# A change to a kernel

A Trainium2 kernel in raw Bass. Each change is traced through the code before it is run; then its result is given, and at the end why.

## The inputs

From the reference program:

~~~python
kernel_name = 'mk_seq_postln_d4_jaxref_r8_6b11e8'
~~~

The reference program's inputs, by name, type and shape:

~~~text
L0_attn_x: float32 [4, 512, 128]
L0_attn_time_decay: float32 [128, 1]
L0_attn_time_first: float32 [128, 1]
L0_attn_time_mix: float32 [1, 1, 128]
L0_attn_Wk: float32 [128, 128]
L0_attn_Wv: float32 [128, 128]
L0_attn_Wr: float32 [128, 128]
L0_attn_Wo: float32 [128, 128]
L0_ffn_W: float32 [8, 128, 128]
L0_ffn_b: float32 [8, 128]
L0_ffn_logits: float32 [8]
L0_ffn_u: float32 [8]
L1_attn_Wq: float32 [8, 8]
L1_attn_Wk: float32 [8, 8]
L1_attn_Wv: float32 [8, 8]
L1_attn_W_out: float32 [128, 128]
L1_attn_b_out: float32 [128]
L1_ffn_gate_w: float32 [8, 128]
L1_ffn_gate_b: float32 [8]
L1_ffn_w1: float32 [8, 128, 176]
L1_ffn_b1: float32 [8, 176]
L1_ffn_w3: float32 [8, 128, 176]
L1_ffn_b3: float32 [8, 176]
L1_ffn_w2: float32 [8, 176, 128]
L1_ffn_b2: float32 [8, 128]
L1_ffn_sw1: float32 [128, 176]
L1_ffn_sb1: float32 [176]
L1_ffn_sw3: float32 [128, 176]
L1_ffn_sb3: float32 [176]
L1_ffn_sw2: float32 [176, 128]
L1_ffn_sb2: float32 [128]
L2_attn_wq: float32 [128, 128]
L2_attn_wk: float32 [128, 128]
L2_attn_wv: float32 [128, 128]
L2_attn_wo: float32 [128, 128]
L2_ffn_ln1_w: float32 [128]
L2_ffn_ln2_w: float32 [128]
L2_ffn_wqkv: float32 [192, 128]
L2_ffn_wo: float32 [128, 128]
L2_ffn_gate_w: float32 [8, 128]
L2_ffn_w13: float32 [8, 512, 128]
L2_ffn_w2: float32 [8, 128, 256]
L3_attn_Wq: float32 [128, 128]
L3_attn_bq: float32 [128]
L3_attn_Wk: float32 [128, 32]
L3_attn_bk: float32 [32]
L3_attn_Wv: float32 [128, 32]
L3_attn_bv: float32 [32]
L3_attn_Wo: float32 [128, 128]
L3_attn_bo: float32 [128]
L3_attn_slopes: float32 [16]
L3_ffn_ln1_g: float32 [128]
L3_ffn_ln1_b: float32 [128]
L3_ffn_w1: float32 [512, 128]
L3_ffn_b1: float32 [512]
L3_ffn_ln2_g: float32 [512]
L3_ffn_ln2_b: float32 [512]
L3_ffn_w2: float32 [128, 512]
L3_ffn_b2: float32 [128]
~~~

## The kernel

This version passes the check below. Parts that the changes do not touch are left out, as marked.

~~~python
from contextlib import ExitStack
import numpy as np
import concourse.bass as bass
from concourse import mybir
F32 = mybir.dt.float32
BF16 = mybir.dt.bfloat16
ALU = mybir.AluOpType
ACT = mybir.ActivationFunctionType
AX_X = mybir.AxisListType.X
AX_XY = mybir.AxisListType.XY
P = 128
NB = 4
T = 512
NT = T // P
H = 16
HD = P // H
GH = 4
NG = H // GH
PARTS = 3
# ... lines 20 to 23 left out
E = 8
NGATE = 9
MASKED = -1.0e30
LN_EPS = 1e-5
(L0_MIX, L0_LINEAR, L1_ATTN, L1_MOE, L2_ATTN, L2_GQA, L2_MOE, L3_ATTN, L3_FFN) = range(9)
LAST = L3_FFN
# ... lines 30 to 32 left out
SUM_AT, NORM_AT, XT_AT, XT_OUT_AT = 2, 4, 6, 6
NORM_BASE = [sum(NB * len(NORMS[q]) for q in range(p)) for p in range(9)]
LAYERS = [
    dict(phase=L1_ATTN, kv=H, scale=P ** -0.5, causal=False, rope=None, alibi=False),
    dict(phase=L2_ATTN, kv=H, scale=HD ** -0.5, causal=True, rope=0, alibi=False),
    dict(phase=L2_GQA, kv=NG, scale=HD ** -0.5, causal=True, rope=1, alibi=False),
    dict(phase=L3_ATTN, kv=NG, scale=1.0, causal=True, rope=None, alibi=True),
]
PREP_USES = [5 if c["rope"] is not None else 3 for c in LAYERS]
PREP_BASE = [sum(NB * n for n in PREP_USES[:i]) for i in range(4)]
CHAINS = [(0,), (1, 2), (3,)]
# ... lines 44 to 46 left out
S_ITEMS = [[(NT - 1 - t, js) for t, js in _CAUSAL] if c["causal"] else _WHOLE for c in LAYERS]
NI = [len(x) for x in S_ITEMS]
ITEM_BASE = [sum(NB * NG * n for n in NI[:i]) for i in range(4)]
# ... lines 50 to 57 left out
def neighbours(L, b, g):
    chain = next(c for c in CHAINS if L in c)
    at = chain.index(L)
    before = chain[at - 1] if at else None
    after = chain[at + 1] if at + 1 < len(chain) else None
    is_first, is_last = isinstance(b, int) and b == 0, isinstance(b, int) and b == NB - 1
    last_block = None if is_first and before is None else (before, NB - 1) if is_first else (L, b - 1)
    next_block = None if is_last and after is None else (after, 0) if is_last else (L, b + 1)
# ... lines 66 to 72 stand in the diff
ACT_START = {L1_MOE: {10: ["q0"], 11: ["q1"], 12: ["v", "k0", "k1"]}, L2_MOE: {8: ["q"], 9: ["k"], 11: ["q1"], 12: ["k1"]}}
PE_PREP = {True: {0: 0, 1: 1, 3: 2, 4: 3, 6: 4}, False: {0: 0, 2: 1, 4: 2}}
DVE_PREP = {True: {1: 0, 2: 1, 4: 2, 5: 3}, False: {5: 2}}
ACT_PREP = {True: {0: ["xts"], 4: ["q0"], 6: ["q1"], 7: ["v", "k0"], 9: ["k1"]},
# ... lines 77 to 83 stand in the diff
for _n, _w in [("l0_k", P), ("l0_v", P), ("l0_r", P), ("l0_o", P), ("l1_out", P),
               ("l2_q", P), ("l2_qs", P), ("l2_k", P), ("l2_ks", P), ("l2_v", P), ("l2_o", P),
               ("g_q", P), ("g_qs", P), ("g_k", 32), ("g_ks", 32), ("g_v", 32), ("g_o", P),
               ("l3_q", P), ("l3_k", 32), ("l3_v", 32), ("l3_o", P), ("l1_gate", E), ("l2_gate", E)]:
# ... lines 88 to 102 left out
def post_index(p, b):
    return b * 2 + p if p <= L0_LINEAR else b + NB * p
def norm_index(p, b):
    return b * 2 + p if p <= L0_LINEAR else b * len(NORMS[p]) + NORM_BASE[p]
def for_blocks(eng, body):
    body(0)
    with eng.Fori(1, NB) as b:
        body(b)
# ... lines 111 to 115 left out
def is_first(b):
    return isinstance(b, int) and b == 0
def is_last(b):
    return isinstance(b, int) and b == NB - 1
# ... lines 120 to 125 stand in the diff
    eng.wait_ge(sem, count)
def build(nc, d):
    ctx = ExitStack()
    with ctx:
        def sb(name, shape, dt=F32):
            return ctx.enter_context(nc.sbuf_tensor(name, shape, dt))
        def sem(name):
            return ctx.enter_context(nc.semaphore(name))
        bank = [ctx.enter_context(nc.psum_tensor(f"bank{i}", [P, T], F32)) for i in range(8)]
        X = sb("X", [P, NB * T])
# ... lines 136 to 138 left out
        XT = sb("XT", [P, NB * T])
# ... lines 140 to 143 left out
        ident = sb("ident", [P, P])
        identb = sb("identb", [P, P], BF16)
# ... lines 146 to 155 left out
        RWT = sb("RWT", [P, NB * T], BF16)
        RW9 = sb("RW9", [NGATE, NB * T])
# ... lines 158 to 162 left out
        PQ = sb("PQ", [P, PARTS, T], BF16)
        PK = sb("PK", [P, PARTS, T], BF16)
        QF = sb("QF", [P, T])
        KF = sb("KF", [P, T])
# ... lines 167 to 172 left out
        PT = [sb(f"PT{i}", [P, GH, T]) for i in range(2)]
        M = [sb(f"M{i}", [P, NT * GH]) for i in range(2)]
        MR = sb("MR", [P, NT * GH])
        MS = [sb(f"MS{i}", [P, NT, PARTS, GH], BF16) for i in range(2)]
        MSB = [sb(f"MSB{i}", [PARTS * GH, T], BF16) for i in range(2)]
        OT = sb("OT", [P, T])
        OR = sb("OR", [P, NT * GH])
        AO = sb("AO", [P, NT, P])
        AOT = sb("AOT", [P, T])
# ... lines 182 to 195 left out
        GL = sb("GL", [P, NB * NT, E])
        GE = sb("GE", [P, NB * NT, E])
        GB = sb("GB", [P, NB * NT, E])
        GR = sb("GR", [P, NB * NT, E])
        GO = sb("GO", [P, NB * NT, E])
        GM = sb("GM", [P, NB * NT])
        GW = sb("GW", [P, NB * NT, NGATE])
        GWR = sb("GWR", [P, NB * NT, NGATE])
        GWP = sb("GWP", [P, NB * NT, PARTS, NGATE], BF16)
        rev = sb("rev", [P, E])
# ... lines 206 to 213 stand in the diff
        HG = PT[0]
        HT2 = PT[1]
        FST = sb("FST", [P, NT, 6])
# ... lines 217 to 227 left out
        y_ready, y_added, var_ready, rstd_ready, normed, x_saved, xt_ready, xt_evac, out_done = (sem(n) for n in (
# ... lines 229 to 233 left out
        (proj_ready, prep_evac, parts_ready, parts_stored, v_placed, s_ready, max_done, m_split, mt_ready, m_evac,
         st_ready, exp_done, pv_done, o_evac, ot_ready, o_normed, ao_ready, ao_evac, xts_ready, alibi_rows) = (sem(n) for n in (
# ... lines 236 to 241 left out
        stack_landed = [sem(f"dma_stack{g}") for g in range(NG)]
# ... lines 243 to 251 left out
        def wc(name):
            return WC[:, W_COLS[name][0]:W_COLS[name][1]]
        def cc(name, i=0, rows=P):
            return CC[0:rows, C_COLS[name][0] + i:C_COLS[name][0] + i + 1]
        def rc(name):
            return RC[:, R_COLS[name][0]:R_COLS[name][1]]
        def blk(t, b):
            return t[:, b * T:(b + 1) * T] if isinstance(b, int) else t[:, bass.ds(b * T, T)]
# ... lines 260 to 265 left out
        def attn_weights(L):
            return [(WQKV1[:, 0, :], None, WQKV1[:, 1, :], None, WQKV1[:, 2, :], wc("l1_out")),
                    (wc("l2_q"), wc("l2_qs"), wc("l2_k"), wc("l2_ks"), wc("l2_v"), wc("l2_o")),
                    (wc("g_q"), wc("g_qs"), wc("g_k"), wc("g_ks"), wc("g_v"), wc("g_o")),
                    (wc("l3_q"), None, wc("l3_k"), None, wc("l3_v"), wc("l3_o"))][L]
# ... lines 271 to 276 left out
        def item(L, b, g, i=0):
            return (b * NG + g) * NI[L] + (ITEM_BASE[L] + i)
        def sequence(L, unit, Fori):
            for g in range(NG):
                unit(L, 0, g)
            with Fori(1, NB - 1) as b:
                for g in range(NG):
# ... lines 284 to 293 stand in the diff
            return any(L == c[-1] for c in CHAINS)
        def q_from(L, t):
            return t * P if LAYERS[L]["causal"] else 0
        def k_to(L, t):
            return (t + 1) * P if LAYERS[L]["causal"] else T
# ... lines 299 to 301 left out
        def _(sp):
# ... lines 303 to 309 left out
            sp.dma_start(ident[:, :], d["ident"]).then_inc(ld_x, 16)
# ... lines 311 to 314 left out
            sp.dma_start(identb[:, :], d["identb"]).then_inc(ld_1, 16)
# ... lines 316 to 363 left out
            def attention_sp(L):
# ... lines 365 to 377 left out
                def unit(L, b, g):
                    prev, follow, ahead, prep, end = neighbours(L, b, g)
# ... lines 380 to 403 left out
        def _(pool):
# ... lines 405 to 415 left out
            def shifted(b):
# ... lines 417 to 420 left out
                g.tensor_tensor(XM0, xs, cols0[:, 0:1].to_broadcast([P, T]), ALU.mult).then_inc(xm0_ready, 1)
# ... lines 422 to 428 left out
            g.memset(RWT[:, :], 0.0).then_inc(pool_const, 1)
            pool.drain()
            def rstd(idx, eps):
                wait(var_ready, idx + 1)
# ... lines 433 to 448 stand in the diff
                    if p == L0_MIX:
                        wait(sel_ready, 1)
                    bias = NEXT_BIAS[p]()
                    g.tensor_tensor(tiles(blk(X, b)), N1[:, :, :], bias.rearrange("p (a b) -> p a b", a=1).to_broadcast([P, NT, P]),
                                    ALU.add).then_inc(x_saved, 1)
                else:
# ... lines 455 to 460 stand in the diff
                        pool.wait_ge(ld_x, 48)
                    shifted(b + 1)
                if not is_first(b):
                    post(L0_MIX, b - 1)
                    post(L0_LINEAR, b - 1)
            for_inner_blocks(pool, layer0_pool)
            def prep_pool(L, b):
# ... lines 468 to 472 left out
                for i, (f, parts, n) in enumerate(((QF, PQ, P), (KF, PK, nk))):
                    x = "qk"[i]
                    if rope:
                        wait(prep_evac, base + 2 * i + 2)
                        g.tensor_tensor(f[0:n, :], RA[0:n, i, :], RB[0:n, i, :], ALU.add).then_inc(rotated, 1)
# ... lines 478 to 481 left out
                    g.tensor_tensor(RA[0:n, i, :], f[0:n, :], parts[0:n, 0, :], ALU.subtract).then_inc(rest_ready, 1)
                    wait(cast_done, B * 4 + 1 + CASTS[rope].index(x + "1"))
                    pool.drain()
                    g.tensor_tensor(parts[0:n, 2, :], RA[0:n, i, :], parts[0:n, 1, :], ALU.subtract).then_inc(parts_ready, 1)
            def place_v(L, b, gg):
                c = LAYERS[L]
                n = GH if c["kv"] == H else 1
                wait(prep_evac, (b + 1) * PREP_USES[L] + PREP_BASE[L])
                wait(pv_done, (U(L, b, gg) - 3) * NT)
# ... lines 491 to 493 left out
            def shift(L, b, gg):
                m = M[gg % 2][:, :].rearrange("p (t j) -> p t j", j=GH)
                r = MR[:, :].rearrange("p (t j) -> p t j", j=GH)
                to = MS[gg % 2]
                wait(max_done, item(L, b, gg, NI[L]))
                wait(mt_ready, U(L, b, gg) - 1)
# ... lines 500 to 505 left out
                g.tensor_tensor(to[:, :, 2, :], r, to[:, :, 1, :], ALU.subtract).then_inc(m_split, 1)
# ... lines 507 to 510 left out
            def attention_pool(L):
# ... lines 512 to 515 left out
                def unit(L, b, gg):
                    prev, follow, ahead, prep, end = neighbours(L, b, gg)
                    if gg == 0:
                        place_v(L, b, 3)
# ... lines 520 to 526 stand in the diff
                    if gg == 3 and ahead:
                        place_v(ahead[0], ahead[1], 2)
# ... lines 529 to 536 stand in the diff
                        wait(gt_evac, b * 2 + 2)
                        wait(y_ready, b + NB * p)
# ... lines 539 to 544 stand in the diff
            start_pool(0)
            post(L0_MIX, NB - 1)
            post(L0_LINEAR, NB - 1)
            attention_pool(0)
            moe_pool(L1_MOE)
            attention_pool(1)
# ... lines 551 to 556 stand in the diff
                wait(fv_ready, b + 1)
                g.tensor_scalar(FVE[:, :], FMS[:, :], LN_EPS, 1.0, ALU.add, ALU.mult)
                pool.drain()
                g.tensor_tensor(FRSTD[:, :], FVE[:, :], neg_half[:, :], ALU.pow).then_inc(fr_ready, 1)
            for_blocks(pool, ffn_pool)
            post(LAST, NB - 1)
        @block.scalar
        def _(act):
            a = nc.scalar
# ... lines 566 to 572 stand in the diff
                    i = a.activation(dst, src, ACT.Copy, scale=cc("ln2_w"))
                elif p == L3_ATTN:
                    i = a.activation(dst, src, ACT.Identity, scale=cc("f_ln1_g"), bias=cc("f_ln1_b"))
                else:
                    i = a.activation(dst, src, ACT.Copy)
                i.then_inc(xt_evac, 1)
# ... lines 579 to 582 left out
            a.activation(cols0[:, 3:4], cc("first"), ACT.Exp).then_inc(c0a, 1)
# ... lines 584 to 590 left out
            def layer0_act(b):
                act.wait_ge(km_ready, b + 1)
                a.activation(KE, KM, ACT.Exp).then_inc(ke_ready, 1)
# ... lines 594 to 599 left out
            def prep_act(L, b, what):
# ... lines 601 to 606 left out
                f, parts, n = ((QF, PQ, P), (KF, PK, nk))[i]
# ... lines 608 to 641 left out
            def o_out(L, u, g):
                act.wait_ge(pv_done, (u + 1) * NT)
                a.activation(OT[:, :], bank[4][:, :], ACT.Copy).then_inc(o_evac, 1)
            def ao_out(L, b):
                B = b + NB * L
                act.wait_ge(ao_ready, B + 1)
                at_least(act, y_ready, b + NB * LAYERS[L]["phase"])
                a.activation(AOT[:, :], bank[6][:, :], ACT.Copy).then_inc(ao_evac, 1)
            def attention_act(L):
# ... lines 651 to 655 left out
                def unit(L, b, g):
                    u = U(L, b, g)
                    prev, follow, ahead, prep, end = neighbours(L, b, g)
                    for i, (kt, js) in enumerate(ST_ITEMS[L]):
# ... lines 660 to 663 left out
                        a.activation(PT[kt % 2][:, js[0]:js[-1] + 1, q0:T],
                                     tiles(bank[st_bank(L, g, i)][:, 0:w * len(js)], len(js)), ACT.Exp,
                                     scale=c["scale"]).then_inc(exp_done, 1)
                        if prep:
                            for what in places[LAYERS[prep[0]]["rope"] is not None].get(i, ()):
                                prep_act(*prep, what)
                        if prev and i == O_OUT_AT:
                            o_out(L, u - 1, g - 1)
                        if follow and i == SHIFT_T_AT + 1:
# ... lines 673 to 694 stand in the diff
                    for c in range(n):
                        act.wait_ge(ab_ready, k0 + c + 1)
                        at_least(act, u_ready, k0 + c + 1 - back(p, c, 2))
                        if p == L1_MOE:
                            a.activation(A1[c % 2], bank[c % 2][:, :], ACT.Identity, bias=cc("m_b1", c)).then_inc(a_evac, 1)
                            act.wait_ge(u_ready, k0 + c + 1)
                            at_least(act, h_ready, k0 + c + 1 - back(p, c, 2))
# ... lines 702 to 708 stand in the diff
                                prep_act(AFTER[p], 0, what)
                for_inner_blocks(act, body)
                xt_out(p, NB - 1)
# ... lines 712 to 721 left out
            def ffn_out(b):
                for c in range(4):
                    act.wait_ge(ft_ready, b * 4 + c + 1)
                    if c == 0:
# ... lines 726 to 731 stand in the diff
                if not is_first(b):
                    ffn_out(b - 1)
# ... lines 734 to 740 stand in the diff
            v = nc.vector
            def stats(src):
                for i in range(NT):
                    v.bn_stats(ST[:, i, :], src[:, i, :])
# ... lines 745 to 748 left out
            def norm(kind, src, dst, idx, first):
# ... lines 750 to 752 left out
                else:
                    v.tensor_tensor(MS2[:, :], MV[:, :, 0], MV[:, :, 0], ALU.mult)
                    dve.drain()
                    v.tensor_tensor(MS2[:, :], MS2[:, :], MV[:, :, 1], ALU.add).then_inc(var_ready, 1)
# ... lines 757 to 764 left out
            def post_sum(p, b):
                pi = post_index(p, b)
                dve.wait_ge(y_ready, pi + 1)
                before = NB * LAST if p == LAST else pi
                if p != L0_MIX or isinstance(b, int):
                    at_least(dve, x_saved, before)
                    at_least(dve, xt_ready, before)
                if p == LAST:
                    at_least(dve, out_done, b * 16)
                if p == L2_MOE:
                    v.tensor_tensor(YB[:, :, :], tiles(Y[:, :]), tiles(blk(X1, b)), ALU.add).then_inc(y_added, 1)
                    dve.drain()
                    v.tensor_tensor(YB[:, :, :], YB[:, :, :], tiles(blk(X, b)), ALU.add)
                else:
                    v.tensor_tensor(YB[:, :, :], tiles(Y[:, :]), tiles(blk(X, b)), ALU.add).then_inc(y_added, 1)
                dve.drain()
                norm(NORMS[p][0], YB, N1, 0, True)
            def post_norm(p, b):
                n0 = norm_index(p, b)
                if len(NORMS[p]) == 1:
                    scale(NORMS[p][0], YB, N2 if p == L2_GQA else N1, n0).then_inc(normed, 1)
                    return
                scale(NORMS[p][0], YB, N1, n0)
                dve.drain()
                norm(NORMS[p][1], N1, N2, 1, False)
            def post_norm2(p, b):
                if len(NORMS[p]) == 2:
                    scale(NORMS[p][1], N1, N2, norm_index(p, b) + 1).then_inc(normed, 1)
# ... lines 793 to 801 left out
            v.tensor_reduce(sel0[:, 4, 2:3], rc("logits"), AX_X, ALU.max)
            dve.drain()
            v.tensor_scalar(sel0[:, 2, :], rc("logits"), sel0[:, 4, 2:3], None, ALU.subtract).then_inc(z2_sem, 1)
# ... lines 805 to 887 left out
            def reduce(L, b, g, i):
# ... lines 889 to 893 left out
                v.tensor_reduce(M[g % 2][:, t * GH + js[0]:t * GH + js[-1] + 1], tiles(bank[S_ORDER[L][i]][:, 0:kl * len(js)], len(js)),
                                AX_X, ALU.max, negate=True).then_inc(max_done, 1)
            def o_norm(L, b, g, u):
# ... lines 897 to 901 left out
                v.tensor_tensor(AO[:, :, g * 32:(g + 1) * 32].rearrange("p t (j e) -> p t j e", j=GH), o[:, :, :, 0:HD],
                                r.to_broadcast([P, NT, GH, HD]), ALU.mult).then_inc(o_normed, 1)
            def attention_dve(L):
# ... lines 905 to 910 left out
                def unit(L, b, g):
                    u = U(L, b, g)
                    prev, follow, ahead, prep, end = neighbours(L, b, g)
                    for i in range(NI[L]):
                        if ahead and i < NI[ahead[0]]:
                            reduce(*ahead, i)
                        if prep:
                            at = DVE_PREP[LAYERS[prep[0]]["rope"] is not None]
                            if i in at:
# ... lines 920 to 996 stand in the diff
                    for c in range(n):
                        dve.wait_ge(a_evac, k0 + c + 1)
                        if p == L1_MOE:
                            at_least(dve, s1_ready, b * n + c + 1 - back(p, c, 2))
                            v.scalar_tensor_tensor(U1[c % 2], bank[2 + c % 2][:, :], cc("m_b3", c), A1[c % 2], ALU.add, ALU.mult).then_inc(u_ready, 1)
                            dve.wait_ge(s1_ready, b * n + c + 1)
                        else:
                            v.tensor_tensor(U1[c % 2], bank[2 + c % 2][:, :], A1[c % 2], ALU.mult).then_inc(u_ready, 1)
                            dve.drain()
# ... lines 1006 to 1015 stand in the diff
                post_sum(p, NB - 1)
                post_norm(p, NB - 1)
            def ternary():
# ... lines 1019 to 1021 left out
                v.tensor_reduce(qa[:, 0, 1:2], w2, AX_X, ALU.add, apply_absolute_value=True).then_inc(qs_ready, 1)
                dve.wait_ge(qm_ready, 1)
                v.tensor_scalar(qa[:, 0, 2:4], bank[5][:, 0:2], 1.0 / (T * P), 1e-5, ALU.mult, ALU.max).then_inc(qm_used, 1)
# ... lines 1025 to 1049 left out
                v.tensor_copy(slope_w[:, :, :], slope_p[:, :].rearrange("p (a b) -> p a b", b=1).to_broadcast([H, PARTS, T])).then_inc(slope_ready, 1)
# ... lines 1051 to 1055 left out
            moe_dve(L2_MOE)
            attention_dve(3)
            def ffn_dve(b):
                for i in range(NT):
                    dve.wait_ge(fu_ready, b * NT + i + 1)
# ... lines 1061 to 1068 stand in the diff
                dve.drain()
                for i in range(NT):
# ... lines 1071 to 1077 stand in the diff
                    r = v.tensor_scalar(HG[:, i, :], HG[:, i, :], FMV[:, i, 0:1], FRSTD[:, i:i + 1], ALU.subtract, ALU.mult)
                r.then_inc(fn_ready, 1)
            ffn_dve(0)
            ffn_dve(1)
            with dve.Fori(2, NB) as b:
# ... lines 1083 to 1086 left out
        def _(pe):
            mm = nc.tensor.matmul
            tr = nc.tensor.transpose
            def xt(p, b, to):
                src = N2 if p in (L2_ATTN, L2_GQA, L3_ATTN) else N1
                pe.wait_ge(normed, post_index(p, b) + 1)
                if p == L0_MIX and not isinstance(b, int):
                    pe.wait_ge(ke_ready, b + 2)
                else:
                    at_least(pe, xt_evac, post_index(p, b))
                for i in range(NT):
                    r = tr(to[:, i * P:(i + 1) * P], src[:, i, :], ident[:, :])
                r.then_inc(xt_ready, 1)
            def y_out(lhs, w, b, p):
                for i in range(NT):
                    r = mm(Y[:, i * P:(i + 1) * P], lhs[:, i * P:(i + 1) * P], w, start=True, stop=True)
                r.then_inc(y_ready, 1)
# ... lines 1104 to 1192 left out
            def shift_t(L, b, g):
# ... lines 1194 to 1196 left out
                to = bank[7][0:PARTS * GH, 0:T // 2].bitcast(BF16)
# ... lines 1198 to 1208 left out
            def ao_t(L, b, preps):
                pe.wait_ge(o_normed, U(L, b, NG - 1) + 2)
                at_least(pe, prep_evac, preps)
                for t in range(NT):
                    r = tr(bank[6][:, t * P:(t + 1) * P], AO[:, t, :], ident[:, :])
                r.then_inc(ao_ready, 1)
            def attention_pe(L):
                c = LAYERS[L]
                p = c["phase"]
                if starts_chain(L):
# ... lines 1219 to 1222 left out
                    pe.wait_ge(xt_evac, NB * p)
                    pe.wait_ge(prep_evac, PREP_BASE[L] + PREP_USES[L])
# ... lines 1225 to 1228 left out
                def unit(L, b, g):
                    u = U(L, b, g)
                    prev, follow, ahead, prep, end = neighbours(L, b, g)
                    for i in range(NI[L]):
# ... lines 1233 to 1235 left out
                        if prep:
                            at = PE_PREP[LAYERS[prep[0]]["rope"] is not None]
# ... lines 1238 to 1244 left out
                        if follow and i == SHIFT_T_AT:
                            shift_t(*follow)
                        if prev and i == O_T_AT:
# ... lines 1248 to 1293 stand in the diff
                    if c == 0:
                        at_least(pe, y_added, b + NB * p)
# ... lines 1296 to 1307 left out
                def body(b):
                    first = isinstance(b, int) and b == 0
                    for c in range(n):
# ... lines 1311 to 1315 left out
                        elif c < SUM_AT:
                            pass
                        elif c == SUM_AT + 1:
                            down(b, 0)
# ... lines 1320 to 1326 stand in the diff
                for_inner_blocks(pe, body)
                down(NB - 1, n - 2)
                down(NB - 1, n - 1)
                pe.wait_ge(prep_evac, PREP_BASE[AFTER[p]] + PREP_USES[AFTER[p]])
                xt(p, NB - 1, bank[7])
                if p == L1_MOE:
                    pe.wait_ge(qs_ready, 1)
                    mm(bank[5][:, 0:2], ones[:, :], qa[:, 0, 0:2], start=True, stop=True).then_inc(qm_ready, 1)
# ... lines 1335 to 1362 left out
            def ffn_pe(b):
                if not is_first(b):
# ... lines 1365 to 1375 stand in the diff
            ffn_down(NB - 1)
def _rotary(interleaved):
# ... lines 1378 to 1468 left out
~~~

## The check

Each version is built for the chip and then run in the instruction-level simulator with its race detector on. The run must end, and the outputs must be finite and agree with the reference within bounds. A version can fail by a data race, a semaphore race, a deadlock, NaN or inf, wrong values, a read of memory that it has not written, or a refusal by the build. The simulator fills memory that was never written with NaN and refuses most reads of bytes that still belong to an earlier tile.

## Change 1, to the kernel above

~~~diff
--- before.py
+++ after.py
@@ -66,7 +66,7 @@
     prev = (L, b, g - 1) if g else last_block and (*last_block, NG - 1)
     follow = (L, b, g + 1) if g < NG - 1 else next_block and (*next_block, 0)
     ahead = (L, b, g + 2) if g < 2 else next_block and (*next_block, g - 2)
-    return prev, follow, ahead, next_block if g == 0 else None, last_block if g < 2 else None
+    return prev, follow, ahead, next_block if g == 0 else None, last_block
 AFTER = {L1_MOE: 1, L2_MOE: 3}
 PE_START = {L1_MOE: {7: 0, 8: 1, 9: 2, 10: 3, 11: 4}, L2_MOE: {7: 0, 8: 1, 9: 2}}
 DVE_START = {L1_MOE: {7: 0, 8: 1, 9: 2, 10: 3}, L2_MOE: {10: 2}}
@@ -77,7 +77,15 @@
             False: {0: ["xts"], 1: ["q"], 3: ["k"], 4: ["q1"], 5: ["v"], 6: ["k1"]}}
 CASTS = {True: ["q0", "q1", "k0", "k1"], False: ["q", "k", "q1", "k1"]}
 SHIFT_T_AT, O_OUT_AT, O_T_AT, O_NORM_AT, AO_T_AT, AO_OUT_AT = 3, 2, 6, 7, 9, 10
-Y_AT, Y_SUM_AT, Y_NORM_AT, Y_NORM2_AT, Y_XT_AT, Y_OUT_AT = 1, 2, 4, 7, 9, 10
+Y_AT, Y_SUM_AT = (1, 1), (1, 3)
+LATER = dict(norm=(2, 2), norm2=(3, 2), xt=(3, 5), out=(3, 6))
+EARLIER = dict(norm=(2, 1), norm2=(2, 3), xt=(2, 6), out=(2, 7))
+GATED_FIRST = NB - 1
+LOGITS_AT, GATES_AT = {2: 0, 4: 1, 9: 2}, 9
+GATES_T_AT = {5: 0, 7: 1, 9: 2}
+LATE_LOGITS_AT, LATE_GATES_AT, LATE_T_AT = 8, 9, 11
+GATED_BY = {0: L1_MOE, 2: L2_MOE}
+BEFORE = {L1_MOE: 0, L2_MOE: 2}
 MOE_CHUNKS = {L1_MOE: 13, L2_MOE: 16}
 MOE_BASE = {L1_MOE: 0, L2_MOE: NB * 13}
 W_COLS, _at = {}, 0
@@ -120,6 +128,8 @@
 def back(p, c, m):
     n = MOE_CHUNKS[p]
     return m if c >= m else c + n - max(j for j in range(n) if j % m == c)
+def end_at(L, b):
+    return EARLIER if is_last(b) and any(L == c[-1] for c in CHAINS) else LATER
 def at_least(eng, sem, count):
     if isinstance(count, int) and count <= 0:
         return
@@ -206,8 +216,8 @@
         sel0 = sb("sel0", [P, 12, E])
         A1 = [PT[0][:, 0, :], PT[0][:, 1, :]]
         U1 = [PT[0][:, 2, :], PT[0][:, 3, :]]
-        S1 = [OT[:, :], AOT[:, :]]
-        H1 = [PT[1][:, i, :] for i in range(NT)] + [AO[:, :, :].rearrange("p a b -> p (a b)")]
+        S1 = [sb(f"S1{i}", [P, T])[:, :] for i in range(2)]
+        H1 = [PT[1][:, i, :] for i in range(NT)] + [sb("H4", [P, T])[:, :]]
         XM0, XM, KM, KE = (PT[0][:, i, :] for i in range(4))
         SG, KV, RWKV = (PT[1][:, i, :] for i in range(3))
         cols0 = sb("cols0", [P, 4])
@@ -284,10 +294,17 @@
                     unit(L, b, g)
             for g in range(NG):
                 unit(L, NB - 1, g)
+        def xt_bank(p, b):
+            here = p in (L1_ATTN, L2_ATTN, L2_GQA, L3_ATTN) and not (is_last(b) and p != L2_ATTN)
+            return bank[6] if here else bank[7]
         def prep_bank(L, b):
             if isinstance(b, int) and b == 0 and starts_chain(L):
                 return bank[5] if L == 0 else bank[7]
             return bank[6]
+        def gate_part(p, part):
+            return (0 if p == L1_MOE else 2) + part
+        def gate_tiles(part):
+            return slice(GATED_FIRST * NT, NB * NT) if part else slice(0, GATED_FIRST * NT)
         def starts_chain(L):
             return any(L == c[0] for c in CHAINS)
         def ends_chain(L):
@@ -433,16 +450,16 @@
                 g.tensor_scalar(VE[:, :], MS2[:, :], eps, 1.0, ALU.add, ALU.mult)
                 pool.drain()
                 g.tensor_tensor(RSTD[:, :], VE[:, :], neg_half[:, :], ALU.pow).then_inc(rstd_ready, 1)
-            def post(p, b):
-                pi = post_index(p, b)
+            def post_root(p, b):
                 n0 = norm_index(p, b)
                 if p == L2_GQA:
                     wait(var_ready, n0 + 1)
                     g.tensor_copy(blk(X1, b), YB[:, :, :].rearrange("p a b -> p (a b)")).then_inc(x_saved, 1)
-                    rstd(n0, LN_EPS)
-                    return
                 rstd(n0, LN_EPS)
-                if p == LAST:
+            def post_save(p, b):
+                pi = post_index(p, b)
+                n0 = norm_index(p, b)
+                if p in (L2_GQA, LAST):
                     return
                 wait(normed, pi + 1) if len(NORMS[p]) == 1 else wait(var_ready, n0 + 2)
                 if p in NEXT_BIAS:
@@ -455,6 +472,9 @@
                     g.tensor_copy(blk(X, b), N1[:, :, :].rearrange("p a b -> p (a b)")).then_inc(x_saved, 1)
                 if len(NORMS[p]) == 2:
                     rstd(n0 + 1, LN_EPS)
+            def post(p, b):
+                post_root(p, b)
+                post_save(p, b)
             def layer0_pool(b):
                 if not is_last(b):
                     if is_first(b):
@@ -520,7 +540,9 @@
                     if prep:
                         prep_pool(*prep)
                     if gg == 1 and end:
-                        post(LAYERS[end[0]]["phase"], end[1])
+                        post_root(LAYERS[end[0]]["phase"], end[1])
+                    if gg == 2 and end:
+                        post_save(LAYERS[end[0]]["phase"], end[1])
                     if gg == 2 and ahead:
                         place_v(ahead[0], ahead[1], 0)
                         place_v(ahead[0], ahead[1], 1)
@@ -529,8 +551,6 @@
                     if ahead:
                         shift(*ahead)
                 sequence(L, unit, pool.Fori)
-                if ends_chain(L):
-                    post(p, NB - 1)
             def moe_pool(p):
                 def body(b):
                     if p == L1_MOE:
@@ -539,6 +559,7 @@
                         g.tensor_copy(RWB[:, :], blk(RW9, b)).then_inc(rwb_ready, 1)
                     if not is_first(b):
                         post(p, b - 1)
+                post(LAYERS[BEFORE[p]]["phase"], NB - 1)
                 for_blocks(pool, body)
                 start_pool(AFTER[p])
                 post(p, NB - 1)
@@ -551,6 +572,7 @@
             attention_pool(2)
             moe_pool(L2_MOE)
             attention_pool(3)
+            post(L3_ATTN, NB - 1)
             def ffn_pool(b):
                 if not is_first(b):
                     post(LAST, b - 1)
@@ -566,7 +588,7 @@
             def xt_out(p, b):
                 act.wait_ge(xt_ready, post_index(p, b) + 1)
                 dst = XTS[:, :] if p == L0_MIX else blk(XT, b)
-                src = (bank[6] if p in (L1_ATTN, L2_ATTN, L2_GQA, L3_ATTN) else bank[7])[:, :]
+                src = xt_bank(p, b)[:, :]
                 if p == L2_ATTN:
                     i = a.activation(dst, src, ACT.Copy, scale=cc("ln1_w"))
                 elif p == L2_GQA:
@@ -673,22 +695,20 @@
                             m_out(*follow)
                         if end and g == 0 and i == AO_OUT_AT:
                             ao_out(*end)
-                        if end and g == 1 and i == Y_OUT_AT:
+                        if end and (g, i) == end_at(L, b)["out"]:
                             xt_out(LAYERS[end[0]]["phase"], end[1])
+                        if L in GATED_BY and is_last(b) and (g, i) == (2, GATES_AT):
+                            gate_exp(GATED_BY[L], 0)
+                sequence(L, unit, act.Fori)
                 sequence(L, unit, act.Fori)
                 if ends_chain(L):
                     o_out(L, U(L, NB - 1, NG - 1), NG - 1)
-                    ao_out(L, NB - 1)
-                    xt_out(p, NB - 1)
+            def gate_exp(p, part):
+                act.wait_ge(gm_ready, gate_part(p, part) + 1)
+                t = gate_tiles(part)
+                a.activation(GE[:, t, :], GL[:, t, :], ACT.Exp).then_inc(ge_ready, 1)
             def moe_act(p):
-                act.wait_ge(gm_ready, 1 if p == L1_MOE else 2)
-                a.activation(GE[:, :, :], GL[:, :, :], ACT.Exp).then_inc(ge_ready, 1)
-                gi = 0 if p == L1_MOE else 1
-                for b in range(NB):
-                    act.wait_ge(gt_ready, (gi * NB + b) * 2 + 1)
-                    a.activation(blk(RW9, b), bank[6][0:NGATE, :], ACT.Copy).then_inc(gt_evac, 1)
-                    act.wait_ge(gt_ready, (gi * NB + b) * 2 + 2)
-                    a.activation(blk(RWT, b)[0:PARTS * NGATE, :], bank[7][0:PARTS * NGATE, 0:T // 2].bitcast(BF16), ACT.Copy).then_inc(gt_evac, 1)
+                L = BEFORE[p]
                 n = MOE_CHUNKS[p]
                 def body(b):
                     k0 = b * n + MOE_BASE[p]
@@ -702,7 +722,14 @@
                             a.activation(S1[c % 2], U1[c % 2], ACT.Silu).then_inc(s1_ready, 1)
                         else:
                             a.activation(A1[c % 2], bank[c % 2][:, :], ACT.Silu).then_inc(a_evac, 1)
-                        if c == XT_OUT_AT and not is_first(b):
+                        if is_first(b):
+                            if c == 0:
+                                ao_out(L, NB - 1)
+                            if c == XT_OUT_AT:
+                                xt_out(LAYERS[L]["phase"], NB - 1)
+                            if c == LATE_GATES_AT:
+                                gate_exp(p, 1)
+                        elif c == XT_OUT_AT:
                             xt_out(p, b - 1)
                         if is_last(b):
                             for what in ACT_START[p].get(c, ()):
@@ -726,6 +753,10 @@
                         at_least(act, y_ready, b + NB * LAST)
                     a.activation(HT2[:, c, :], bank[4 + c % 2][:, :], ACT.Identity, scale=cc("f_ln2_g", c), bias=cc("f_ln2_b", c)).then_inc(ft_evac, 1)
             def ffn_act(b):
+                if is_first(b):
+                    ao_out(3, NB - 1)
+                if isinstance(b, int) and b == 1:
+                    xt_out(L3_ATTN, NB - 1)
                 act.wait_ge(xt_evac, b + NB * LAST - NB + 1)
                 at_least(act, fu_ready, b * NT)
                 a.activation(XTS[:, :], blk(XT, b), ACT.Copy).then_inc(xts_ready, 1)
@@ -734,7 +765,10 @@
                 for i in range(NT):
                     act.wait_ge(fb_ready, b * NT + i + 1)
                     a.activation(HG[:, i, :], HG[:, i, :], ACT.Gelu).then_inc(fg_ready, 1)
-            for_blocks(act, ffn_act)
+            ffn_act(0)
+            ffn_act(1)
+            with act.Fori(2, NB) as b:
+                ffn_act(b)
             ffn_out(NB - 1)
         @block.vector
         def _(dve):
@@ -920,77 +954,91 @@
                                 prep_dve(*prep, at[i])
                         if prev and i == O_NORM_AT:
                             o_norm(*prev, u - 1)
-                        if end and g == 1 and i == Y_SUM_AT:
+                        if end and (g, i) == Y_SUM_AT:
                             post_sum(LAYERS[end[0]]["phase"], end[1])
-                        if end and g == 1 and i == Y_NORM_AT:
+                        if end and (g, i) == end_at(L, b)["norm"]:
                             post_norm(LAYERS[end[0]]["phase"], end[1])
-                        if end and g == 1 and i == Y_NORM2_AT:
+                        if end and (g, i) == end_at(L, b)["norm2"]:
                             post_norm2(LAYERS[end[0]]["phase"], end[1])
+                        if L in GATED_BY and is_last(b):
+                            if (g, i) == (2, GATES_AT):
+                                gates(GATED_BY[L], 0)
+                            if g == 3 and i in GATES_T_AT:
+                                gates_out(GATED_BY[L], GATES_T_AT[i], bank[0])
+                                gates_out(GATED_BY[L], GATES_T_AT[i], bank[1], True)
                 sequence(L, unit, dve.Fori)
                 if ends_chain(L):
                     o_norm(L, NB - 1, NG - 1, U(L, NB - 1, NG - 1))
-                    post_sum(p, NB - 1)
-                    post_norm(p, NB - 1)
-                    post_norm2(p, NB - 1)
-            def top(src, onehot, tmp, keep):
-                bc = lambda t: t.rearrange("p (a b) -> p a b", b=1).to_broadcast([P, NB * NT, E])
-                v.tensor_reduce(GM[:, :], src, AX_X, ALU.max)
-                dve.drain()
-                v.tensor_tensor(tmp, src, bc(GM[:, :]), ALU.is_ge)
-                dve.drain()
-                v.tensor_tensor(tmp, tmp, rev[:, :].rearrange("p (a b) -> p a b", a=1).to_broadcast([P, NB * NT, E]), ALU.mult)
-                dve.drain()
-                v.tensor_reduce(GM[:, :], tmp, AX_X, ALU.max)
-                dve.drain()
-                v.tensor_tensor(onehot, tmp, bc(GM[:, :]), ALU.is_equal)
-                dve.drain()
-            def gates(p):
+            def top(src, onehot, tmp, mx):
+                n = src.shape[1]
+                bc = lambda t: t.rearrange("p (a b) -> p a b", b=1).to_broadcast([P, n, E])
+                v.tensor_reduce(mx, src, AX_X, ALU.max)
+                dve.drain()
+                v.tensor_tensor(tmp, src, bc(mx), ALU.is_ge)
+                dve.drain()
+                v.tensor_tensor(tmp, tmp, rev[:, :].rearrange("p (a b) -> p a b", a=1).to_broadcast([P, n, E]), ALU.mult)
+                dve.drain()
+                v.tensor_reduce(mx, tmp, AX_X, ALU.max)
+                dve.drain()
+                v.tensor_tensor(onehot, tmp, bc(mx), ALU.is_equal)
+                dve.drain()
+            def gates(p, part):
+                t = gate_tiles(part)
+                n = t.stop - t.start
+                bc = lambda x: x.rearrange("p (a b) -> p a b", b=1).to_broadcast([P, n, E])
+                mx, ge, gb, go, gl, gr, gw, gwr = GM[:, t], GE[:, t, :], GB[:, t, :], GO[:, t, :], GL[:, t, :], GR[:, t, :], GW[:, t, :], GWR[:, t, :]
+                parts = GWP[:, t, :, :]
+                dve.wait_ge(lg_ready, gate_part(p, part) + 1)
+                lg = bank[7 if part else 5][:, 0:n * E].rearrange("p (a b) -> p a b", b=E)
+                v.tensor_reduce(mx, lg, AX_X, ALU.max)
+                dve.drain()
+                v.tensor_tensor(gl, lg, bc(mx), ALU.subtract).then_inc(gm_ready, 1)
+                dve.wait_ge(ge_ready, gate_part(p, part) + 1)
+                v.tensor_reduce(mx, ge, AX_X, ALU.add)
+                dve.drain()
+                v.reciprocal(mx, mx)
+                dve.drain()
+                v.tensor_tensor(ge, ge, bc(mx), ALU.mult)
+                dve.drain()
+                if p == L1_MOE:
+                    v.tensor_tensor(gb, ge, rc("gate_b").rearrange("p (a b) -> p a b", a=1).to_broadcast([P, n, E]), ALU.add)
+                else:
+                    v.tensor_copy(gb, ge)
+                dve.drain()
+                top(gb, go, gr, mx)
+                v.scalar_tensor_tensor(gb, go, MASKED, gb, ALU.mult, ALU.add)
+                dve.drain()
+                top(gb, gl, gr, mx)
+                v.tensor_tensor(go, go, gl, ALU.add)
+                dve.drain()
+                w = GW[:, t, 0:E]
+                v.memset(GW[:, t, E:NGATE], 1.0 if p == L1_MOE else 0.0)
+                v.tensor_tensor(w, ge, go, ALU.mult)
+                dve.drain()
+                if p == L2_MOE:
+                    v.tensor_reduce(mx, w, AX_X, ALU.add)
+                    dve.drain()
+                    v.reciprocal(mx, mx)
+                    dve.drain()
+                    v.tensor_tensor(w, w, bc(mx), ALU.mult)
+                    dve.drain()
+                v.tensor_copy(parts[:, :, 0, :], gw)
+                dve.drain()
+                v.tensor_tensor(gwr, gw, parts[:, :, 0, :], ALU.subtract)
+                dve.drain()
+                v.tensor_copy(parts[:, :, 1, :], gwr)
+                dve.drain()
+                v.tensor_tensor(parts[:, :, 2, :], gwr, parts[:, :, 1, :], ALU.subtract).then_inc(gw_ready, 1)
+            def gates_out(p, b, src, parts=False):
                 gi = 0 if p == L1_MOE else 1
-                bc = lambda t: t.rearrange("p (a b) -> p a b", b=1).to_broadcast([P, NB * NT, E])
-                dve.wait_ge(lg_ready, gi + 1)
-                lg = bank[5][:, 0:NB * NT * E].rearrange("p (a b) -> p a b", b=E)
-                v.tensor_reduce(GM[:, :], lg, AX_X, ALU.max)
-                dve.drain()
-                v.tensor_tensor(GL[:, :, :], lg, bc(GM[:, :]), ALU.subtract).then_inc(gm_ready, 1)
-                dve.wait_ge(ge_ready, gi + 1)
-                v.tensor_reduce(GM[:, :], GE[:, :, :], AX_X, ALU.add)
-                dve.drain()
-                v.reciprocal(GM[:, :], GM[:, :])
-                dve.drain()
-                v.tensor_tensor(GE[:, :, :], GE[:, :, :], bc(GM[:, :]), ALU.mult)
-                dve.drain()
-                if p == L1_MOE:
-                    v.tensor_tensor(GB[:, :, :], GE[:, :, :], rc("gate_b").rearrange("p (a b) -> p a b", a=1).to_broadcast([P, NB * NT, E]), ALU.add)
+                dve.wait_ge(gt_ready, (gi * NB + b) * 2 + (2 if parts else 1))
+                if parts:
+                    v.tensor_copy(blk(RWT, b)[0:PARTS * NGATE, :], src[0:PARTS * NGATE, 0:T // 2].bitcast(BF16)).then_inc(gt_evac, 1)
                 else:
-                    v.tensor_copy(GB[:, :, :], GE[:, :, :])
-                dve.drain()
-                top(GB[:, :, :], GO[:, :, :], GR[:, :, :], True)
-                v.scalar_tensor_tensor(GB[:, :, :], GO[:, :, :], MASKED, GB[:, :, :], ALU.mult, ALU.add)
-                dve.drain()
-                top(GB[:, :, :], GL[:, :, :], GR[:, :, :], False)
-                v.tensor_tensor(GO[:, :, :], GO[:, :, :], GL[:, :, :], ALU.add)
-                dve.drain()
-                w = GW[:, :, 0:E]
-                v.memset(GW[:, :, E:NGATE], 1.0 if p == L1_MOE else 0.0)
-                v.tensor_tensor(w, GE[:, :, :], GO[:, :, :], ALU.mult)
-                dve.drain()
-                if p == L2_MOE:
-                    v.tensor_reduce(GM[:, :], w, AX_X, ALU.add)
-                    dve.drain()
-                    v.reciprocal(GM[:, :], GM[:, :])
-                    dve.drain()
-                    v.tensor_tensor(w, w, bc(GM[:, :]), ALU.mult)
-                    dve.drain()
-                v.tensor_copy(GWP[:, :, 0, :], GW[:, :, :])
-                dve.drain()
-                v.tensor_tensor(GWR[:, :, :], GW[:, :, :], GWP[:, :, 0, :], ALU.subtract)
-                dve.drain()
-                v.tensor_copy(GWP[:, :, 1, :], GWR[:, :, :])
-                dve.drain()
-                v.tensor_tensor(GWP[:, :, 2, :], GWR[:, :, :], GWP[:, :, 1, :], ALU.subtract).then_inc(gw_ready, 1)
+                    v.tensor_copy(blk(RW9, b), src[0:NGATE, :]).then_inc(gt_evac, 1)
             def moe_dve(p):
-                gates(p)
                 n = MOE_CHUNKS[p]
+                before = LAYERS[BEFORE[p]]["phase"]
                 def body(b):
                     k0 = b * n + MOE_BASE[p]
                     first = isinstance(b, int) and b == 0
@@ -1006,10 +1054,17 @@
                         at_least(dve, yc_done, k0 + c + 1 - back(p, c, NH1[p]))
                         v.tensor_tensor(H1[c % NH1[p]], bank[4 + c % 2][:, :], (S1 if p == L1_MOE else U1)[c % 2],
                                         ALU.mult).then_inc(h_ready, 1)
-                        if c == SUM_AT and not first:
-                            post_sum(p, b - 1)
-                        if c == NORM_AT and not first:
-                            post_norm(p, b - 1)
+                        end = (before, NB - 1) if first else (p, b - 1)
+                        if c == SUM_AT:
+                            post_sum(*end)
+                        if c == NORM_AT:
+                            post_norm(*end)
+                        if c == NORM_AT + 1:
+                            post_norm2(*end)
+                        if first and c == LATE_GATES_AT:
+                            gates(p, 1)
+                        if first and c in (LATE_T_AT, LATE_T_AT + 1):
+                            gates_out(p, NB - 1, bank[7], c > LATE_T_AT)
                         if is_last(b) and c in DVE_START[p]:
                             prep_dve(AFTER[p], 0, DVE_START[p][c])
                 for_inner_blocks(dve, body)
@@ -1061,8 +1116,7 @@
                     if i == 0:
                         at_least(dve, ft_ready, b * 4)
                     v.tensor_tensor(HG[:, i, :], bank[i][:, :], rc("f_b1"), ALU.add).then_inc(fb_ready, 1)
-                if not is_first(b):
-                    post_sum(LAST, b - 1)
+                post_sum(LAST, b - 1) if not is_first(b) else post_sum(L3_ATTN, NB - 1)
                 for i in range(NT):
                     dve.wait_ge(fg_ready, b * NT + i + 1)
                     v.bn_stats(FST[:, i, :], HG[:, i, :])
@@ -1071,7 +1125,10 @@
                     v.bn_aggr(FMV[:, i, :], FST[:, i, :])
                 dve.drain()
                 v.tensor_copy(FMS[:, :], FMV[:, :, 1]).then_inc(fv_ready, 1)
-                if not is_first(b):
+                if is_first(b):
+                    post_norm(L3_ATTN, NB - 1)
+                    post_norm2(L3_ATTN, NB - 1)
+                else:
                     post_norm(LAST, b - 1)
                 dve.wait_ge(fr_ready, b + 1)
                 for i in range(NT):
@@ -1248,46 +1305,66 @@
                             o_t(L, u - 1, u + 2 if follow else u + 1, not follow)
                         if end and g == 0 and i == AO_T_AT:
                             ao_t(*end, PREP_BASE[prep[0]] + (prep[1] + 1) * PREP_USES[prep[0]] if prep else PREP_BASE[L] + NB * PREP_USES[L])
-                        if end and g == 1 and i == Y_AT:
+                        if end and (g, i) == Y_AT:
                             pe.wait_ge(ao_evac, end[1] + NB * end[0] + 1)
                             y_out(AOT, attn_weights(end[0])[5], end[1], LAYERS[end[0]]["phase"])
-                        if end and g == 1 and i == Y_XT_AT:
+                        if end and (g, i) == end_at(L, b)["xt"]:
                             xt(LAYERS[end[0]]["phase"], end[1], bank[6])
+                        if L in GATED_BY and is_last(b):
+                            if g == 2 and i in LOGITS_AT:
+                                logits(GATED_BY[L], LOGITS_AT[i], bank[5])
+                            if g == 3 and i in GATES_T_AT:
+                                gates_t(GATED_BY[L], GATES_T_AT[i], bank[0])
+                                gates_t(GATED_BY[L], GATES_T_AT[i], bank[1], True)
                 sequence(L, unit, pe.Fori)
                 if ends_chain(L):
                     values(L, NB - 1, NG - 1, NT - 1)
                     o_t(L, U(L, NB - 1, NG - 1), U(L, NB - 1, NG - 1) + 1, True)
-                    ao_t(L, NB - 1, NB * PREP_USES[L] + PREP_BASE[L])
-                    pe.wait_ge(ao_evac, NB * L + NB)
-                    y_out(AOT, attn_weights(L)[5], NB - 1, p)
-                    xt(p, NB - 1, bank[6])
+            def last_ao(L):
+                ao_t(L, NB - 1, NB * PREP_USES[L] + PREP_BASE[L])
+            def last_y(L):
+                pe.wait_ge(ao_evac, NB * L + NB)
+                y_out(AOT, attn_weights(L)[5], NB - 1, LAYERS[L]["phase"])
+            def scored(L):
+                pe.wait_ge(exp_done, ITEM_BASE[L] + NB * NG * NI[L])
+                pe.wait_ge(max_done, ITEM_BASE[L] + NB * NG * NI[L])
+            def logits(p, b, to):
+                pe.wait_ge(xt_evac, NB * (p - 1) + b + 1)
+                first = 0 if b < GATED_FIRST else b
+                if b == 0:
+                    pe.wait_ge(max_done, ITEM_BASE[BEFORE[p]] + NB * NG * NI[BEFORE[p]])
+                for i in range(b * NT, (b + 1) * NT):
+                    at = (i - first * NT) * E
+                    r = mm(to[:, at:at + E], XT[:, i * P:(i + 1) * P], wc("l1_gate" if p == L1_MOE else "l2_gate"), start=True, stop=True)
+                if b >= GATED_FIRST - 1:
+                    r.then_inc(lg_ready, 1)
+            def gates_t(p, b, to, parts=False):
+                gi = 0 if p == L1_MOE else 1
+                pe.wait_ge(gw_ready, gate_part(p, b // GATED_FIRST) + 1)
+                at_least(pe, gt_evac, (gi * NB + b) * 2 + (1 if parts else 0))
+                for i in range(NT):
+                    if parts:
+                        r = tr(to[0:PARTS * NGATE, 0:T // 2].bitcast(BF16)[:, i * P:(i + 1) * P],
+                               GWP[:, b * NT + i, :, :].rearrange("p a b -> p (a b)"), identb[:, :])
+                    else:
+                        r = tr(to[0:NGATE, i * P:(i + 1) * P], GW[:, b * NT + i, :], ident[:, :])
+                r.then_inc(gt_ready, 1)
             def moe_pe(p):
                 gi = 0 if p == L1_MOE else 1
+                L = BEFORE[p]
                 n = MOE_CHUNKS[p]
-                pe.wait_ge(xt_evac, NB * p)
+                scored(L)
                 pe.wait_ge(ld_m1 if p == L1_MOE else ld_m2, 80 if p == L1_MOE else 64)
                 pe.wait_ge(pool_const, 3)
-                for i in range(NB * NT):
-                    r = mm(bank[5][:, i * E:(i + 1) * E], XT[:, i * P:(i + 1) * P], wc("l1_gate" if p == L1_MOE else "l2_gate"),
-                           start=True, stop=True)
-                r.then_inc(lg_ready, 1)
-                pe.wait_ge(gw_ready, gi + 1)
-                for b in range(NB):
-                    at_least(pe, gt_evac, (gi * NB + b) * 2)
-                    for i in range(NT):
-                        r = tr(bank[6][0:NGATE, i * P:(i + 1) * P], GW[:, b * NT + i, :], ident[:, :])
-                    r.then_inc(gt_ready, 1)
-                    to = bank[7][0:PARTS * NGATE, 0:T // 2].bitcast(BF16)
-                    for i in range(NT):
-                        r = tr(to[:, i * P:(i + 1) * P], GWP[:, b * NT + i, :, :].rearrange("p a b -> p (a b)"), identb[:, :])
-                    r.then_inc(gt_ready, 1)
-                pe.wait_ge(gt_evac, (gi * NB + NB) * 2)
+                pe.wait_ge(gt_evac, (gi * NB + GATED_FIRST) * 2)
                 def up(b, c):
                     k0 = b * n + MOE_BASE[p]
                     at_least(pe, u_ready, k0 + c + 1 - back(p, c, 2))
                     at_least(pe, h_ready, k0 + c + 1 - back(p, c, 2))
                     mm(bank[c % 2][:, :], MW1[:, c * P:(c + 1) * P], blk(XT, b), start=True, stop=True)
                     mm(bank[2 + c % 2][:, :], MW3[:, c * P:(c + 1) * P], blk(XT, b), start=True, stop=True)
+                    if c == 0 and is_last(b):
+                        pe.wait_ge(gt_evac, (gi * NB + NB) * 2)
                     mm(bank[4 + c % 2][:, :], SEL[:, c, :], blk(RWT, b), start=True, stop=True).then_inc(ab_ready, 1)
                 def down(b, c):
                     k = b * n + MOE_BASE[p] + c
@@ -1320,7 +1397,18 @@
                             down(b, 1)
                         elif c > SUM_AT + 1:
                             down(b, c - 2)
-                        if c == XT_AT and not first:
+                        if first:
+                            if c == 0:
+                                last_ao(L)
+                            if c == 1:
+                                last_y(L)
+                            if c == XT_AT:
+                                xt(LAYERS[L]["phase"], NB - 1, bank[7])
+                            if c == LATE_LOGITS_AT:
+                                logits(p, NB - 1, bank[7])
+                            if c in (LATE_T_AT, LATE_T_AT + 1):
+                                gates_t(p, NB - 1, bank[7], c > LATE_T_AT)
+                        elif c == XT_AT:
                             xt(p, b - 1, bank[7])
                         if is_last(b) and c in PE_START[p]:
                             prep_pe(AFTER[p], 0, PE_START[p][c])
@@ -1365,11 +1453,15 @@
                     ffn_turn(b - 1)
                 pe.wait_ge(xts_ready, b + (2 * 4 + 1))
                 if is_first(b):
-                    pe.wait_ge(xt_evac, NB * LAST)
+                    scored(3)
                 for i in range(NT):
                     at_least(pe, fb_ready, b * NT + i + 1 - NT)
                     mm(bank[i][:, :], XTS[:, i * P:(i + 1) * P], FW1[:, :], start=True, stop=True).then_inc(fu_ready, 1)
-                if not is_first(b):
+                if is_first(b):
+                    last_ao(3)
+                    last_y(3)
+                    xt(L3_ATTN, NB - 1, bank[7])
+                else:
                     ffn_down(b - 1)
             for_blocks(pe, ffn_pe)
             ffn_turn(NB - 1)
~~~

### Trace

Step 1, the hunks in order.
- neighbours: `end` is now `last_block` for every g, not only g < 2.
- Constants: Y_*_AT become (g, i) pairs, and LATER, EARLIER, the gate tables, GATED_BY and BEFORE are added. `end_at` is new.
- S1 and H1[4] get buffers of their own (three [P, T] F32 tiles, 2 KiB per partition each).
- xt_bank, gate_part and gate_tiles are new helpers.
- Pool: `post` splits into post_root (unit gg 1) and post_save (gg 2). The chain-end post moves to moe_pool and in front of ffn_pool.
- ACT: xt_out uses xt_bank. The attention unit uses end_at and calls gate_exp. The `sequence(L, unit, act.Fori)` area changes. ao_out and xt_out of the last block move to moe_act and ffn_act. The RW9 and RWT copies leave ACT. ffn_act is peeled for blocks 0 and 1.
- DVE: post_sum, norm and norm2 are placed by pair. gates is split into parts 0 and 1, and gates_out copies into RW9 and RWT. The tail moves into moe_dve and ffn_dve.
- PE: logits, gates_t, last_ao, last_y and scored are added, with banks 5, 0, 1 and 7.

Step 2, `end` for all g. Pool's users test gg == 1 and gg == 2. The ACT, DVE and PE users compare a pair or g == 0. LATER has norm at (2, 2) and xt at (3, 5), so g = 3 needs `end`, and `last_block` now gives it. For L = 0, b = 0, last_block is None and nothing is emitted. This agrees across the four engines.

Step 3, xt bank agreement. For L = 0, last block, `end` is (0, 2), so PE writes bank[6] and ACT's xt_bank(L1_ATTN, 2) gives bank[6]. For NB-1, PE in moe_pe writes bank[7]. xt_bank has is_last true and p != L2_ATTN, so it gives bank[7]. L2_ATTN's last block is handled inside layer 2's units with bank[6], and the `p != L2_ATTN` term keeps bank[6]. The two sides match.

Step 4, the ACT attention hunk. The printed result is
`gate_exp(GATED_BY[L], 0)`
`sequence(L, unit, act.Fori)` (added)
`sequence(L, unit, act.Fori)` (context)
`if ends_chain(L):`.
Is the second line perhaps a removed one? The header says -673,22 +695,20. The hunk has 11 context lines, 11 removed and 9 added. That gives 22 old and 20 new lines, so both calls are present. ACT therefore emits all 16 units of each layer twice, while PE, DVE and Pool keep a single call each.

Step 5, what the second pass does on layer 0. Semaphores only grow and the waits are absolute. After the first pass ACT has passed every st_ready wait of layer 0. The second pass restarts at unit(0, 0, 0), whose counts are low ones. The lines between the `for i` and the activation (660-663) are left out, but they can only be the same waits with the same b, g and i. Their counts were met once already, so they cannot hold ACT back. The first repeated instruction is
`a.activation(PT[kt % 2][:, js[0]:js[-1] + 1, q0:T], tiles(bank[st_bank(L, g, i)]...), ACT.Exp, ...).then_inc(exp_done, 1)`.
It writes PT[0] or PT[1] and reads a score bank.

Step 6, who else holds PT then. PE's tail after its own single sequence is `values(L, NB - 1, NG - 1, NT - 1)`, the matmuls over the last key tile, kt = 3, in PT[1]. They follow the final exp of ACT's first pass. ACT's queue goes directly from that exp into repeated exps over both PT halves. A wait that would order PE's read before ACT's overwrite would need pv_done at the last unit's total. The first repeated units ask for counts of unit 0. The wait with the full total is `act.wait_ge(pv_done, (u + 1) * NT)` in the tail o_out, after both passes. So PE reads PT[1] while ACT may rewrite it, and nothing orders them. That is a data race in SBUF.

Step 7, more collisions of the same kind. The repeated units also call prep_act, which rewrites PQ and PK parts from bank[6] through already met waits. They call ao_out, which copies bank[6] to AOT, and xt_out, which writes blk(XT, b) again from bank[6]. Meanwhile DVE runs its layer 0 tail and PE enters moe_pe with `scored(L)`. Those waits on exp_done are met by the first pass, so `up(0, 0)` writes banks 0, 2 and 4 while ACT still reads score banks. The two touch the same bank and quadrants with no order, which the Trainium skill's PSUM page calls a collision that raises an error. DVE then writes U1 in PT[0] as well, although its a_evac wait holds it until ACT leaves the second pass.

Step 8, could it hang before any race? The repeated waits are all satisfied, since no semaphore is cleared in the printed lines. PE and DVE need nothing from ACT that the second pass withholds for ever, as the tail o_out still comes afterwards. No cycle appears on layer 0. Later, exp_done, m_evac, xt_evac and prep_evac are ahead by a whole layer, so waits in layer 1 pass early. That makes still more races and wrong values, not a stall. The increments of exp_done, m_evac and xt_evac come from one engine in order, so for these this is excess counting, with unordered memory access as its consequence.

Step 9, the remaining places. `gates(p, 0)` works on 12 tiles, so bank[5] columns 0:96, and logits writes `at` from 0 to 88 with E = 8, which fits. Part 1 uses 4 tiles in bank[7] with `first = b`, so columns 0:32. lg_ready rises at b = 2 and b = 3, two per MoE, matching gate_part. gt_evac wants 6 before the MoE and 8 before the last block's SEL matmul. gates_out adds 2 per block, so both counts are reached. The RWT copy in DVE is BF16 from PSUM to SBUF, a legal read. ffn_act's peel gives xt_out at block 1 after the LAST-related wait `xt_evac, b + NB*LAST - NB + 1`. At b = 1 that needs the counts of blocks 0 and 1, and last-block evacuation precedes it, so no stall is seen. The new S1 and H4 tiles add 6 KiB. The total cannot be formed from the printed lines.

Step 10, weighing. The doubled ACT sequence is certain on every schedule, because the repeated writes to PT and reads of score banks have no ordering against PE's tail and moe_pe. It begins with layer 0, before any output exists. Wrong values would follow but are met later, and a semaphore finding is less direct. The forecast is a data race between ACT's second pass and PE.

Verdict before the run: it fails with a data race (chance of passing: 2 in 100).

### Result

The version produced NaN or inf.

~~~text
NonfiniteError: bank7 has 3 nan elements, 0.048828125%
~~~

## Trying a fix

Step 4 found it: ACT emits `sequence(L, unit, act.Fori)` twice. The 3 NaN of 6144 elements in bank7 fit the `[12, 512]` BF16 view of `shift_t`. Which unit produced them is not printed. One call must go; step 9 also misses a stall in `ffn_act(0)`.

~~~diff
--- before.py
+++ after.py
@@ -701,5 +701,4 @@
                             gate_exp(GATED_BY[L], 0)
                 sequence(L, unit, act.Fori)
-                sequence(L, unit, act.Fori)
                 if ends_chain(L):
                     o_out(L, U(L, NB - 1, NG - 1), NG - 1)
@@ -754,6 +753,4 @@
                     a.activation(HT2[:, c, :], bank[4 + c % 2][:, :], ACT.Identity, scale=cc("f_ln2_g", c), bias=cc("f_ln2_b", c)).then_inc(ft_evac, 1)
             def ffn_act(b):
-                if is_first(b):
-                    ao_out(3, NB - 1)
                 if isinstance(b, int) and b == 1:
                     xt_out(L3_ATTN, NB - 1)
@@ -761,4 +758,6 @@
                 at_least(act, fu_ready, b * NT)
                 a.activation(XTS[:, :], blk(XT, b), ACT.Copy).then_inc(xts_ready, 1)
+                if is_first(b):
+                    ao_out(3, NB - 1)
                 if not is_first(b):
                     ffn_out(b - 1)
~~~

One pass restores ACT's counts. The second edit matches PE's order: `ffn_pe(0)` waits for `xts_ready` 9 before `last_ao(3)`, while ACT waited for `ao_ready` before the XTS copy that likely supplies the ninth count. The doubled pass would have hidden that cycle. The move adds no increment and no memory. A left-out wait, such as the one on `rwb_ready` or before a bank6 write, may still hide a stall or a race, so the odds stay moderate. Chance of passing: 62 in 100.

The patched version passed the check.

The pass confirms the two hunks together; neither ran alone, so the move of `ao_out` behind the XTS copy is not proven needed, and the patched version was not run on a chip. That this copy gives the ninth `xts_ready` count is a reading of left-out lines, as the forecast's "likely" admits. The patch cures the doubled pass and gives up no part of the change. Which instruction made the NaN stays open.

## Why change 1 failed

The rule comes from the code: the waits are absolute counts, and no printed line clears a counter, so each unit may be emitted once per queue. Before the change the single `sequence` call kept that. A second fault likely stood in `ffn_act(0)`: a wait must not stand on one queue ahead of work that the other queue needs before it can serve that wait. Before the change both queues had `ao_out` and `ao_t` in the attention tail, ahead of the XTS copy and its wait. A chip would be harmed by the doubled pass too: scores, PT and preparation buffers are reused without order, and by the Trainium skill's PSUM page two engines in one bank and quadrant at once raise an error and can return wrong data.

The trace in hindsight. Steps 4 and 5 found the cause. Step 8 is false where it says that `m_evac`, `xt_evac` and `prep_evac` are ahead by a whole layer. After layer 0 the surplus of `xt_evac` covers three of the four blocks, because the units there evacuate the output only of blocks 0 to 2. That of `prep_evac` covers at most three, because they prepare only blocks 1 to 3, and DVE may raise a part of each block's count (those lines are left out). That of `m_evac` covers at most 15 of the 16 units, because the last unit has no `follow` for `m_out`. Steps 8 and 10 foresaw wrong values, but step 10 took an unordered pair to be reported first; the run stopped on NaN in bank 7.

Step 9 is false where it puts `xt_out` after the `xt_evac` wait, though it stands before, and its "so no stall is seen" looked only at block 1. In `ffn_act(0)`, `ao_out` waits for `ao_ready` 16. PE issues `last_ao(3)` only after `xts_ready` 9, likely raised by the XTS copy that stood behind `ao_out`. With a single sequence this would be a cycle (not run). In the failing version the repeated "xts" preparations likely push `xts_ready` past 9, so PE could instead read an XTS not yet refreshed (not run). The patched version copies XTS first, which breaks the cycle.

To carry over. When a whole loop is duplicated on one engine under absolute semaphore counts, follow the surplus increments into later waits, and expect bad data as well as a race report. When tail work moves into the next phase on several queues, check that no queue waits ahead of work that another queue needs before it can serve that wait.
